# A change to a kernel

A Trainium2 kernel in raw Bass. Each change is traced through the code before it is run; then its result is given, and at the end why.

## The inputs

From the reference program:

~~~python
kernel_name = 'mk_audio_tower_d1_tok_audfeat512_r4_9cf363'
~~~

The reference program's inputs, by name, type and shape:

~~~text
x: float32 [64, 750, 2]
L0_tok_W: float32 [256, 128]
L0_tok_b: float32 [128]
L0_tok_gamma: float32 [128]
L0_tok_beta: float32 [128]
L0_attn_in_proj_w: float32 [384, 128]
L0_attn_in_proj_b: float32 [384]
L0_attn_out_proj_w: float32 [128, 128]
L0_attn_out_proj_b: float32 [128]
L0_attn_t: float32 [8]
L0_ffn_router_w: float32 [16, 128]
L0_ffn_gate_w: float32 [16, 128, 256]
L0_ffn_up_w: float32 [16, 128, 256]
L0_ffn_down_w: float32 [16, 256, 128]
~~~

## The kernel

This version passes the check below. Parts that the changes do not touch are left out, as marked.

~~~python
from contextlib import ExitStack
import numpy as np
import concourse.bass as bass
from concourse import mybir
F32 = mybir.dt.float32
U32 = mybir.dt.uint32
I32 = mybir.dt.int32
ALU = mybir.AluOpType
ACT = mybir.ActivationFunctionType
AX_X = mybir.AxisListType.X
P = 128
B = 64
S = 10
T = S // 2
D = 128
H = 8
DH = D // H
E = 16
F = 256
TOPK = 2
TOK = B * S
CHUNKS = S + 1
WROW = 2 * F + F
MAXB = TOK // P
NOV = (TOK * TOPK - E) // P
BLK = E + 1
ROWS = E * TOK
ROW = D + 3
TAIL = 4
NBUF = 4
FILL = 10
EPS_TOK = 1e-3
EPS_LN = 1e-5
FAR = -1e30
C_ID = 0
C_TRI = C_ID + P
C_ONE = C_TRI + P
# ... lines 38 to 44 stand in the diff
C_BLK = C_THR + MAXB - 1
C_DST = C_BLK + NOV
C_TOK = C_DST + TOPK * T
C_WQKV = C_TOK + T
C_WOUT = C_WQKV + 3 * D
C_WROUTE = C_WOUT + D
C_BQKV = C_WROUTE + E
C_END = C_BQKV + 3
def constants():
# ... lines 54 to 56 left out
    c[:, C_TRI:C_TRI + P] = p[:, None] < p[None, :]
    c[:, C_ONE:C_ONE + P] = 1.0
    c[:, C_HEAD + (S - 1) * H:C_HEAD + S * H] = (p[:, None] // DH == np.arange(H)[None, :]) * DH ** -0.5
    c[:, C_IOTA:C_IOTA + E] = np.arange(E)
# ... lines 61 to 63 left out
    c[0:2, C_DIST:C_DIST + T * S] = (-(q - np.arange(S)[None, None, :]) ** 2.0).reshape(2, T * S)
    c[:, C_HALF:C_HALF + T] = -0.5
    c[:, C_THR:C_THR + MAXB - 1] = P * np.arange(1, MAXB)
    c[:, C_BLK:C_BLK + NOV] = np.arange(NOV)
    dst = TOPK * np.arange(T)[None, :] + np.arange(TOPK)[:, None]
    c[:, C_DST:C_TOK] = dst.reshape(1, -1) + TOPK * T * p[:, None]
    c[:, C_TOK:C_WQKV] = P * np.arange(T)[None, :] + p[:, None]
    return c
def audio_tower(nc, first, rows_d, gb, t_head, table, toks, expert_w, out):
    with ExitStack() as ctx:
        def sb(name, shape, dt=F32):
            return ctx.enter_context(nc.sbuf_tensor(name, shape, dt))
        def sem(name):
            return ctx.enter_context(nc.semaphore(name))
        ps = ctx.enter_context(nc.psum_tensor("ps", [P, 8, 512], F32))
# ... lines 79 to 85 stand in the diff
        headT = sb("headT", [2, H])
        cst = sb("cst", [P, C_END])
        expW = sb("expW", [P, E * WROW])
        stats = sb("stats", [P, T, 6])
        mv = sb("mv", [P, T, 2])
# ... lines 91 to 102 stand in the diff
        bias = sb("bias", [2, T, S * H])
# ... lines 104 to 132 stand in the diff
        novi = sb("novi", [1, E])
        eom = sb("eom", [1, NOV, E])
        eov = sb("eov", [1, NOV, E])
# ... lines 136 to 156 left out
        disp = nc.dram_tensor("disp", [ROWS, ROW], F32).ap()
# ... lines 158 to 168 left out
        s_filled = sem("s_filled")
# ... lines 170 to 179 left out
        qk_ps = sem("qk_ps")
        k_ready = sem("k_ready")
        q_ready = sem("q_ready")
        v_ps = sem("v_ps")
        v_ready = sem("v_ready")
        bias_ready = sem("bias_ready")
        prod_first = sem("prod_first")
        prod_ready = sem("prod_ready")
        sT_ps = sem("sT_ps")
        sT_ready = sem("sT_ready")
        scores_ps = sem("scores_ps")
# ... lines 191 to 212 stand in the diff
        ctl_ready = sem("ctl_ready")
        s_disp = sem("s_disp")
        xs_in = [sem(f"xs_in{u}") for u in range(NBUF)]
# ... lines 216 to 233 left out
        yb_in = [sem(f"yb_in{n}") for n in range(2)]
        fin_ready = sem("fin_ready")
        s_out = sem("s_out")
# ... lines 237 to 267 stand in the diff
        def stream_ps(t):
            return ps[:, SCORES[t], 3 * P:3 * P + D]
        OVER_ROWS = 3
        def combined(t):
            return ps[:, (1, 5)[t // 4], (t % 4) * D:(t % 4 + 1) * D]
        block = ctx.enter_context(nc.Block())
        @block.sync
        def _(sp):
# ... lines 276 to 279 left out
            sp.dma_start(disp.rearrange("(p n r) c -> p n (r c)", p=P, r=FILL),
                         blank[:, :, :].rearrange("p r c -> p (r c)").unsqueeze(1)
                         .broadcast_to([P, ROWS // P // FILL, FILL * ROW])).then_inc(s_filled, 16)
# ... lines 283 to 287 left out
            sp.dma_start(ybuf.rearrange("(p n) c -> p n c", p=P),
                         zeros[:, :].unsqueeze(1).broadcast_to([P, TOPK * T, D])).then_inc(y_clear, 16)
            sp.wait_ge(s_disp, 16 * T * TOPK)
            for u in range(NBUF):
                sp.dma_start(xs[:, u, :], disp[u * TOK:u * TOK + P, :]).then_inc(xs_in[u], 16)
            with sp.Fori(1, E // NBUF) as g:
                for u in range(NBUF):
                    row = sp.snap((g * NBUF + u) * TOK)
                    sp.wait_ge(xs_used, g * NBUF + (u - NBUF + 1))
                    sp.dma_start(xs[:, u, :], disp[bass.ds(row, P), :]).then_inc(xs_in[u], 16)
            sp.wait_ge(ctl_ready, 1)
            n_over = sp.value_load(ctl[0:1, 0:1], min_val=0, max_val=NOV)
            row = sp.value_load(ctl[0:1, 1 + NOV:2 + NOV], min_val=0, max_val=ROWS // P - 1) * P
            sp.wait_ge(xs_used, E - NBUF + 1)
            sp.dma_start(xs[:, 0, :], disp[bass.ds(row, P), :]).then_inc(xs_in[0], 16)
# ... lines 303 to 307 left out
            with sp.If(n_over > 1):
                with sp.Fori(1, NOV) as i:
                    with sp.If(i < n_over):
                        row = sp.snap(sp.value_load(ctl[0:1, bass.ds(i + (1 + NOV), 1)],
                                                    min_val=0, max_val=ROWS // P - 1) * P)
                        sp.wait_ge(comb_ps, i + (TAIL - 1))
                        sp.dma_start(xs[:, 0, :], disp[bass.ds(row, P), :]).then_inc(xs_over, 16)
            sp.wait_ge(fin_ready, 1)
            sp.dma_start(out.rearrange("b (t r) d -> r b t d", r=2)[0], fin[0:B, :, :]).then_inc(s_out, 16)
            sp.wait_ge(s_out, 16 * 2)
        @block.gpsimd
        def _(pool):
            nc.gpsimd.memset(blank[:, :, :], 0.0).then_inc(s_blank, 1)
            pool.wait_ge(s_blank, 1)
            nc.gpsimd.memset(blank[:, :, D:ROW], float(4 * TOPK * TOK)).then_inc(s_blank, 1)
            pool.wait_ge(in_table, 16)
            def power(n, a, b):
                pool.wait_ge(var_ready, n)
                nc.gpsimd.tensor_tensor(rstd[:, a:b], mve[:, a:b], cst[:, C_HALF + a:C_HALF + b],
                                        ALU.pow).then_inc(rstd_ready, 1)
            for n in range(4):
                power(1 + n, *HALVES[n % 2])
            pool.wait_ge(in_ln, 16)
            pool.wait_ge(h_ready, 2)
            nc.gpsimd.tensor_tensor(hb[:, :, :], h[:, :, :], gbo[:, 2, :].unsqueeze(1).broadcast_to([P, T, D]),
# ... lines 333 to 373 stand in the diff
                    in_=ys[:, u, :], in_offset=None, bounds_check=TOPK * TOK - 1,
                    oob_is_err=False).then_inc(done, 16)
            pool.wait_ge(y_clear, 16)
            with pool.Fori(0, SENT_Y // NBUF) as g:
                for u in range(NBUF):
                    pool.wait_ge(y_ready, g * NBUF + (u + 1))
                    pool.sem_inc(y_taken, 1)
# ... lines 381 to 385 left out
        def _(act):
            act.wait_ge(tokB_clear, 1)
            act.dma_start(tokB[0:1, :], rows_d).then_inc(in_rows, 16)
# ... lines 389 to 444 stand in the diff
                nc.scalar.copy(xsT[:, b, :], ps[:, bank, 0:P]).then_inc(xsT_ready, 1)
                nc.scalar.copy(meta[:, bass.ds(e, 1), :].rearrange("p a c -> p (a c)"),
                               xs[:, src, D:ROW]).then_inc(xs_used, 1)
# ... lines 448 to 450 left out
            def take_result(b, n, e):
                act.wait_ge(y_ps, e + 1)
                nc.scalar.copy(yt[:, n, :], ps[:, RESULT[b], 0:D]).then_inc(yt_ready, 1)
# ... lines 454 to 476 left out
            act.dma_start(out.rearrange("b (t r) d -> r b t d", r=2)[1], fin[B:P, :, :]).then_inc(s_out, 16)
        @block.vector
        def _(dve):
            count = [0]
            def mark(ins):
                count[0] += 1
                ins.then_inc(dv, 1)
                return count[0]
            def need(step):
# ... lines 486 to 491 stand in the diff
            def centre(n, a, b):
                for t in range(a, b):
                    dve.wait_ge(proj_ps, t + 1)
                    got = mark(nc.vector.bn_stats(stats[:, t, :], ps[:, t, 0:D]))
                    if t > a:
                        need(aggregated)
                        mark(nc.vector.scalar_tensor_tensor(pg[:, t - 1, :], ps[:, t - 1, 0:D], mv[:, t - 1, 0:1],
                                                            gbo[:, 0, :], ALU.subtract, ALU.mult))
                    need(got)
                    aggregated = mark(nc.vector.bn_aggr(mv[:, t, :], stats[:, t, :]))
                need(aggregated)
                nc.vector.tensor_scalar(mve[:, a:b], mv[:, a:b, 1], EPS_TOK, None, ALU.add).then_inc(var_ready, 1)
                return mark(nc.vector.scalar_tensor_tensor(pg[:, b - 1, :], ps[:, b - 1, 0:D], mv[:, b - 1, 0:1],
                                                           gbo[:, 0, :], ALU.subtract, ALU.mult))
            def scale(n, a, b, centred):
# ... lines 507 to 512 left out
                nc.vector.sem_inc(h_ready, 1)
# ... lines 514 to 519 left out
                nc.vector.tensor_scalar(mve[:, a:b], mv[:, a:b, 1], EPS_LN, None, ALU.add).then_inc(var_ready, 1)
            def normal(n, a, b):
                dve.wait_ge(rstd_ready, n)
                for t in range(a, b):
                    nc.vector.tensor_scalar(xn[:, t, :], h[:, t, :], mv[:, t, 0:1], rstd[:, t:t + 1],
                                            ALU.subtract, ALU.mult).then_inc(xn_ready, 1)
# ... lines 526 to 536 left out
            need(mark(nc.vector.tensor_tensor(sig[:, 0, :], headT[:, :], headT[:, :], ALU.mult)))
            need(mark(nc.vector.scalar_tensor_tensor(sig[:, 1, :], sig[:, 0, :], 2.0, sig[:, 0, :],
                                                     ALU.mult, ALU.mult)))
            need(mark(nc.vector.tensor_scalar(sig[:, 2, :], sig[:, 1, :], 1e-37, None, ALU.max)))
            need(mark(nc.vector.reciprocal(sig[:, 3, :], sig[:, 2, :])))
            dve.wait_ge(in_table, 16)
            need(mark(nc.vector.tensor_tensor(
                bias[:, :, :].rearrange("r t (k h) -> r (t k) h", h=H),
                cst[0:2, C_DIST:C_DIST + T * S].unsqueeze(2).broadcast_to([2, T * S, H]),
                sig[:, 3, :].unsqueeze(1).broadcast_to([2, T * S, H]), ALU.mult)))
            nc.vector.tensor_scalar(bias[:, :, :], bias[:, :, :], FAR, None, ALU.max).then_inc(bias_ready, 1)
# ... lines 548 to 652 stand in the diff
            need(mark(nc.vector.tensor_tensor(ovm[:, :, :], chosen[:, :].unsqueeze(2).broadcast_to([1, E, MAXB - 1]),
                                              cst[0:1, C_THR:C_BLK].unsqueeze(1).broadcast_to([1, E, MAXB - 1]),
                                              ALU.is_gt)))
            need(mark(nc.vector.tensor_reduce(nov[:, :], ovm[:, :, :], AX_X, ALU.add)))
            need(mark(nc.vector.tensor_tensor_scan(novi[:, :], cst[0:1, C_ONE:C_ONE + E], nov[:, :], 0.0,
                                                   ALU.mult, ALU.add)))
            mark(nc.vector.tensor_copy(ctl[0:1, 0:1], novi[0:1, E - 1:E]))
            need(mark(nc.vector.tensor_tensor(
                eom[:, :, :], novi[0:1, :].unsqueeze(1).broadcast_to([1, NOV, E]),
                cst[0:1, C_BLK:C_BLK + NOV].unsqueeze(2).broadcast_to([1, NOV, E]), ALU.is_le)))
            mark(nc.vector.tensor_tensor(eov[:, :, :], eom[:, :, :], nov[0:1, :].unsqueeze(1)
                                         .broadcast_to([1, NOV, E]), ALU.mult))
            need(mark(nc.vector.tensor_reduce(eof[:, :], eom[:, :, :], AX_X, ALU.add)))
            mark(nc.vector.tensor_reduce(eob[:, :], eov[:, :, :], AX_X, ALU.add))
            need(mark(nc.vector.tensor_scalar(eof2[:, :], eof[:, :], float(E - 1), None, ALU.min)))
# ... lines 668 to 673 left out
            nc.vector.sem_inc(ctl_ready, 1)
            def gated(b, e):
                dve.wait_ge(sg_ready, e + 1)
                nc.vector.tensor_tensor(hid[:, b % 2, :], sg[:, b, :], ps[:, GATE[b], F:2 * F],
                                        ALU.mult).then_inc(hid_ready, 1)
# ... lines 679 to 682 left out
            def result(b, u, e):
                dve.wait_ge(y_ps, e + 1)
                nc.vector.tensor_copy(yi[:, u:u + 1], meta[:, bass.ds(e, 1), 0:1].rearrange("p a c -> p (a c)"))
                nc.vector.tensor_scalar(ys[:, u, :], ps[:, RESULT[b], 0:D],
                                        meta[:, bass.ds(e, 1), 1:2].rearrange("p a c -> p (a c)"), None,
                                        ALU.mult).then_inc(y_ready, 1)
# ... lines 689 to 694 left out
            def spread(n, e):
# ... lines 696 to 698 left out
                nc.vector.tensor_scalar(comb[:, n, :], iota[:, :], m[:, 2:3], m[:, 1:2],
                                        ALU.is_equal, ALU.mult).then_inc(comb_ready, 1)
# ... lines 701 to 715 left out
            dve.wait_ge(h2_ready, T)
# ... lines 717 to 730 left out
            need(summed)
            nc.vector.tensor_tensor(fin[:, 0:4, :], acc[:, 0:4, :],
                                    ps[:, 1, :].rearrange("p (t d) -> p t d", t=4), ALU.add)
            nc.vector.tensor_tensor(fin[:, 4, :], acc[:, 4, :], combined(4), ALU.add).then_inc(fin_ready, 1)
        @block.tensor
        def _(pe):
            mm = nc.tensor.matmul
            def keep_clock(n, bank=IDLE):
                for _ in range(n):
                    mm(ps[:, bank, 0:P], zeros[:, :], zeros[:, :], start=True, stop=True)
            pe.wait_ge(zeros_set, 1)
            keep_clock(8)
            pe.wait_ge(in_rows, 16)
# ... lines 744 to 755 stand in the diff
                nc.tensor.transpose(ps[:, t, P:2 * P], xn[:, t, :], ident).then_inc(xnT_ps, 1)
            def values(k):
                return mm(ps[:, VALUES + k // 4, (k % 4) * D:(k % 4 + 1) * D],
                          xnT[:, k, :, :].rearrange("p r b -> p (r b)"),
# ... lines 760 to 769 stand in the diff
            def scores(i, first=0, end=S):
                o = ps[0:S * H, SCORES[i], P:2 * P]
# ... lines 772 to 785 stand in the diff
                if end == S:
                    last.then_inc(sT_ps, 1)
            def scores_T(i):
# ... lines 789 to 866 stand in the diff
                nc.tensor.transpose(ps[:, bank, 0:P], xs[:, src, 0:D], ident).then_inc(xsT_ps, 1)
            def gate_up(b, e, w):
                pe.wait_ge(xsT_ready, e + 1)
                mm(ps[:, GATE[b], :], xsT[:, b, :], expW[:, bass.ds(w * WROW, 2 * F)],
                   start=True, stop=True).then_inc(g_ps, 1)
            def hidden_T(b, e):
                pe.wait_ge(hid_ready, e + 2)
                for c in range(2):
                    last = nc.tensor.transpose(ps[:, HID_T, c * P:(c + 1) * P],
                                               hid[:, b, c * P:(c + 1) * P], ident)
                last.then_inc(hidT_ps, 1)
            def down(b, e, w):
                pe.wait_ge(hidT_ready, e + 1)
                for c in range(2):
                    last = mm(ps[:, RESULT[b], 0:D], hidT[:, b, c, :],
                              expW[:, bass.ds(w * WROW + (2 * F + c * D), D)], start=(c == 0), stop=(c == 1))
                last.then_inc(y_ps, 1)
            def combine(n, made, first=False):
                pe.wait_ge(yt_ready, made)
                pe.wait_ge(comb_ready, made)
                for t in range(T):
                    last = mm(combined(t), comb[:, n, t * P:(t + 1) * P], yt[:, n, :], start=first and t % 4 == 0,
                              stop=True, skip_group_check=True)
                last.then_inc(comb_ps, 1)
# ... lines 891 to 934 left out
_ARGS = ["first", "rows", "gb", "t_head", "table", "toks", "expert_w"]
def kernel(x, L0_tok_W, L0_tok_b, L0_tok_gamma, L0_tok_beta, L0_attn_in_proj_w, L0_attn_in_proj_b,
           L0_attn_out_proj_w, L0_attn_out_proj_b, L0_attn_t, L0_ffn_router_w, L0_ffn_gate_w,
           L0_ffn_up_w, L0_ffn_down_w):
    import numpy as _np
# ... lines 940 to 942 left out
    a = _np.ascontiguousarray
    xf = _np.asarray(x).reshape(B, -1)[:, :CHUNKS * P]
    ex = [a(_np.asarray(L0_ffn_gate_w).transpose(1, 0, 2)),
          a(_np.asarray(L0_ffn_up_w).transpose(1, 0, 2)),
          a(_np.asarray(L0_ffn_down_w).reshape(E, 2, P, D).transpose(2, 0, 1, 3).reshape(P, E, 2 * D))]
    inb = _np.asarray(L0_attn_in_proj_b)
    x_t = xf.reshape(B, CHUNKS, P).transpose(2, 1, 0).reshape(P, CHUNKS * B)
# ... lines 950 to 956 stand in the diff
                                  _np.asarray(L0_ffn_router_w).T, inb.reshape(3, D).T], axis=1),
        "toks": _np.arange(TOK, dtype=_np.float32),
        "expert_w": _np.concatenate(ex, axis=2).reshape(P, E * WROW),
# ... lines 960 to 966 left out
    out = nc.dram_tensor("out_dram", (B, S, D), _mybir.dt.float32, kind="ExternalOutput").ap()
# ... lines 968 to 970 left out
~~~

## The check

Each version is built for the chip and then run in the instruction-level simulator with its race detector on. The run must end, and the outputs must be finite and agree with the reference within bounds. A version can fail by a data race, a semaphore race, a deadlock, NaN or inf, wrong values, a read of memory that it has not written, or a refusal by the build. The simulator fills memory that was never written with NaN and refuses most reads of bytes that still belong to an earlier tile. The race detector takes semaphore waits and drains, with what follows from them, as order. Queue order serves between TensorE's matmuls and transposes, except in the row-tile case below; on another engine it does not order a compute instruction's write after an earlier compute instruction's read, whatever the distance. It also counts as data races, when nothing orders them, two engines on one PSUM bank and 32-partition quadrant, reads included; two matmuls from different row tiles of one tiling mode into one bank and quadrant; and two Pool instructions in which different Q7 cores both read or both write the same 16 partitions, the cores being counted from each operand's start partition. A wait on an engine's compute instruction covers its earlier compute instructions. Most reads of SBUF or PSUM bytes last written under another tensor's name are refused, padding included.

## Change 1, to the kernel above

~~~diff
--- before.py
+++ after.py
@@ -38,7 +38,7 @@
 C_HEAD = C_ONE + P
 C_IOTA = C_HEAD + (2 * S - 1) * H
 C_EBASE = C_IOTA + E
-C_PAR = C_EBASE + E
+C_PAR = C_EBASE + TOPK * E
 C_DIST = C_PAR + P
 C_HALF = C_DIST + T * S
 C_THR = C_HALF + T
@@ -79,7 +79,7 @@
         xw = sb("xw", [P, CHUNKS * B + 2 * D])
         xT = xw[:, 0:CHUNKS * B]
         tokW = xw[:, CHUNKS * B:].rearrange("p (c d) -> p c d", c=2)
-        tokB = sb("tokB", [P, D])
+        tokB = sb("tokB", [P, 2 * D])
         ones = sb("ones", [P, P])
         zeros = sb("zeros", [P, P])
         gbo = sb("gbo", [P, 3, D])
@@ -91,12 +91,15 @@
         mve = sb("mve", [P, T])
         rstd = sb("rstd", [P, T])
         nmr = sb("nmr", [P, T])
+        lnv = sb("lnv", [P, T])
+        negm = sb("negm", [P, T])
+        eps = sb("eps", [P, 1])
         pg = sb("pg", [P, T, D])
         h = sb("h", [P, T, D])
         hb = sb("hb", [P, T, D])
         xn = sb("xn", [P, T, D])
         xnT = sb("xnT", [P, S, 2, B])
-        qT = sb("qT", [P, TOK])
+        qT = sb("qT", [P, P])
         kT = sb("kT", [P, TOK])
         actw = sb("actw", [1, 1])
         sig = sb("sig", [2, 4, H])
@@ -104,29 +107,23 @@
         prod = sb("prod", [P, T, S * P])
         sT = sb("sT", [S * H, T, P])
         mx = sb("mx", [P, 2, H])
-        sc = sb("sc", [P, 2, S * H])
-        ex = sb("ex", [P, 2, S * H])
         den = sb("den", [P, 2, H])
         rden = sb("rden", [P, 2, H])
         pn = sb("pn", [P, 2, S * H])
         v = sb("v", [P, S * D])
-        prodv = sb("prodv", [P, 2, S * D])
-        osum = sb("osum", [P, 2, D])
+        prodv = sb("prodv", [P, 3, S * D])
         oT = sb("oT", [P, T, P])
         h2 = sb("h2", [P, T, D])
         pay = sb("pay", [P, TOPK, T, ROW])
         x2T = sb("x2T", [P, T, P])
         top = sb("top", [P, T, 8])
         topi = sb("topi", [P, T, 8], U32)
-        idxf = sb("idxf", [P, T, TOPK])
         oh = sb("oh", [P, T, TOPK, E])
-        mask = sb("mask", [P, T, E])
-        cum = sb("cum", [P, T, E])
+        cum = sb("cum", [P, T, TOPK, E])
         chosen = sb("chosen", [1, E])
         ed = sb("ed", [P, T])
         ed1 = sb("ed1", [P, T])
-        spick = sb("spick", [P, T, TOPK, E])
-        slotf = sb("slotf", [P, T, TOPK])
+        spick = sb("spick", [P, T, TOPK, TOPK, E])
         slot = sb("slot", [P, T, TOPK], U32)
         ovm = sb("ovm", [1, E, MAXB - 1])
         nov = sb("nov", [1, E])
@@ -191,22 +188,23 @@
         sub_ready = sem("sub_ready")
         exp_ready = sem("exp_ready")
         pn_ready = sem("pn_ready")
+        wv_ready = sem("wv_ready")
         pv_ready = sem("pv_ready")
-        osum_ready = sem("osum_ready")
         o_ps = sem("o_ps")
         oT_ready = sem("oT_ready")
         a_ps = sem("a_ps")
-        pl = sem("pl")
+        al = sem("al")
         stats_ready = sem("stats_ready")
-        nmr_ready = sem("nmr_ready")
         x2_ready = sem("x2_ready")
         h2_ready = sem("h2_ready")
         x2T_ps = sem("x2T_ps")
         x2T_ready = sem("x2T_ready")
         lg_ps = sem("lg_ps")
         top_ready = sem("top_ready")
+        ed_made = sem("ed_made")
         ed_ready = sem("ed_ready")
-        mask_ready = sem("mask_ready")
+        oh_ready = sem("oh_ready")
+        cum_ready = sem("cum_ready")
         rank_ps = sem("rank_ps")
         cnt_ps = sem("cnt_ps")
         slot_ready = sem("slot_ready")
@@ -237,31 +235,32 @@
         ident = cst[:, C_ID:C_ID + P]
         outW = cst[:, C_WOUT:C_WOUT + D]
         routeW = cst[:, C_WROUTE:C_WROUTE + E]
-        SCORES = (0, 4, 5, 6, 7)
+        KEYS, VALUES, QUERIES = 0, 2, 6
+        SCORES = (5, 0, 4, 3, 6)
         HEADS, ROUTE = 1, 2
-        VALUES = 5
-        IDLE = 7
-        FREED = 3
-        SENT = (0, 1, 2, 4, 8, TOPK * T)
-        EARLY = 2
+        IDLE = 5
+        FREED = 7
+        ON_POOL = (0, 2)
         GATE, ROWS_T, HID_T, RESULT = (0, 1, 3, 4), 5, 6, (7, 2)
         FIRST_ROWS = (5, 6, 7)
         HALVES = ((0, 3), (3, T))
         SENT_Y = BLK - TAIL
-        def products(engine, i, a=0, b=S):
+        def products(engine, i, query, a=0, b=S):
             return engine.tensor_tensor(
                 prod[:, i, a * P:b * P].rearrange("p (k r b) -> p k r b", k=b - a, r=2),
-                qT[:, i * P:(i + 1) * P].rearrange("p (r b) -> p r b", r=2).unsqueeze(1)
-                .broadcast_to([P, b - a, 2, B]),
+                query.rearrange("p (r b) -> p r b", r=2).unsqueeze(1).broadcast_to([P, b - a, 2, B]),
                 kT[:, a * B:b * B].rearrange("p (k b) -> p k b", k=b - a).unsqueeze(2)
                 .broadcast_to([P, b - a, 2, B]), ALU.mult)
         def filled(t):
-            return cst[:, C_EBASE:C_EBASE + E] if t == 0 else cum[:, t - 1, :]
-        def weighted_values(engine, i):
+            return (cst[:, C_EBASE:C_EBASE + TOPK * E].rearrange("p (j e) -> p j e", j=TOPK) if t == 0
+                    else cum[:, t - 1, :, :])
+        def weights_of(i):
+            return ps[:, SCORES[i], 0:S * H]
+        def weighted_values(engine, i, weights):
             return engine.tensor_tensor(
-                prodv[:, i % 2, :].rearrange("p (n d) -> p n d", d=DH),
+                prodv[:, i % 3, :].rearrange("p (n d) -> p n d", d=DH),
                 v[:, :].rearrange("p (n d) -> p n d", d=DH),
-                pn[:, i % 2, :].unsqueeze(2).broadcast_to([P, S * H, DH]), ALU.mult)
+                weights.unsqueeze(2).broadcast_to([P, S * H, DH]), ALU.mult)
         def twice(t):
             return (xnT[:, 2 * t:2 * t + 2, :, :],
                     ps[:, t, P:2 * P].rearrange("p (r b) -> p r b", r=2).unsqueeze(2).broadcast_to([P, 2, 2, B]))
@@ -333,41 +332,18 @@
                                     ALU.add).then_inc(hb_ready, 1)
             pool.wait_ge(k_ready, 1)
             pool.wait_ge(q_ready, 1)
-            for i in range(EARLY, T):
-                products(nc.gpsimd, i).then_inc(prod_ready, 1)
-            def weigh(i):
-                pool.wait_ge(v_ready, 1)
-                pool.wait_ge(pn_ready, i + 1)
-                weighted_values(nc.gpsimd, i).then_inc(pv_ready, 1)
-            def dispatch(t, j):
-                if t == 0 and j == 0:
-                    pool.wait_ge(s_filled, 16)
+            products(nc.gpsimd, T - 1, qT[:, :]).then_inc(prod_ready, 1)
+            pool.wait_ge(v_ready, 1)
+            for n, i in enumerate(ON_POOL):
+                pool.wait_ge(pn_ready, n + 1)
+                weighted_values(nc.gpsimd, i, pn[:, n, :]).then_inc(pv_ready, 1)
+            pool.wait_ge(s_filled, 16)
+            for t in range(T):
                 pool.wait_ge(slot_ready, t + 1)
-                pool.wait_ge(x2_ready, TOPK * t + j + 1)
-                nc.gpsimd.indirect_dma_start(
-                    out=disp, out_offset=bass.IndirectOffsetOnAxis(ap=slot[:, t, j:j + 1], axis=0),
-                    in_=pay[:, j, t, :], in_offset=None).then_inc(s_disp, 16)
-            def scale_and_shift(t):
-                pool.wait_ge(stats_ready, t + 1)
-                nc.gpsimd.tensor_scalar(mve[:, t:t + 1], mv[:, t, 1:2], EPS_LN, None, ALU.add).then_inc(pl, 1)
-                pool.wait_ge(pl, 3 * t + 1)
-                nc.gpsimd.tensor_tensor(rstd[:, t:t + 1], mve[:, t:t + 1], cst[:, C_HALF + t:C_HALF + t + 1],
-                                        ALU.pow).then_inc(pl, 1)
-                pool.wait_ge(pl, 3 * t + 2)
-                nc.gpsimd.tensor_scalar(nmr[:, t:t + 1], mv[:, t, 0:1], rstd[:, t:t + 1], -1.0,
-                                        ALU.mult, ALU.mult).then_inc(pl, 1)
-                pool.wait_ge(pl, 3 * t + 3)
-                pool.sem_inc(nmr_ready, 1)
-            weigh(1)
-            sent = 0
-            for j in range(T + 1):
-                if j < T:
-                    scale_and_shift(j)
-                if j + 2 < T:
-                    weigh(j + 2)
-                for n in range(sent, SENT[j]):
-                    dispatch(n // TOPK, n % TOPK)
-                sent = SENT[j]
+                for j in range(TOPK):
+                    nc.gpsimd.indirect_dma_start(
+                        out=disp, out_offset=bass.IndirectOffsetOnAxis(ap=slot[:, t, j:j + 1], axis=0),
+                        in_=pay[:, j, t, :], in_offset=None).then_inc(s_disp, 16)
             def scatter(u, done):
                 nc.gpsimd.indirect_dma_start(
                     out=ybuf, out_offset=bass.IndirectOffsetOnAxis(ap=yi[:, u:u + 1], axis=0),
@@ -389,56 +365,79 @@
             act.dma_start(gbo[:, :, :].rearrange("p a d -> p (a d)"), gb.partition_broadcast(P)).then_inc(in_ln, 16)
             act.dma_start(cst[:, :], table).then_inc(in_table, 16)
             act.wait_ge(ones_set, 1)
+            nc.scalar.preload_act_table_set("natural_log_exp_and_others")
             nc.scalar.activation(actw[:, :], ones[0:1, 0:1], ACT.Exp)
             act.wait_ge(in_table, 16)
             for t in range(0, T, 2):
                 act.wait_ge(xnT_ps, t + 1)
                 nc.scalar.copy(*twice(t)).then_inc(xnT_even, 1)
             act.wait_ge(qk_ps, 1)
-            nc.scalar.activation(kT[:, :], ps[:, 0:2, :].rearrange("p a b -> p (a b)")[:, 0:TOK],
+            nc.scalar.activation(kT[:, :], ps[:, KEYS:KEYS + 2, :].rearrange("p a b -> p (a b)")[:, 0:TOK],
                                  ACT.Identity, bias=cst[:, C_BQKV + 1:C_BQKV + 2]).then_inc(k_ready, 1)
+            act.wait_ge(qk_ps, 2)
+            nc.scalar.copy(qT[:, :], ps[:, QUERIES + 1, 0:P]).then_inc(q_ready, 1)
             act.wait_ge(v_ps, 1)
             nc.scalar.copy(v[:, :], ps[:, VALUES:VALUES + 3, :].rearrange("p a b -> p (a b)")[:, 0:S * D]
                            ).then_inc(v_ready, 1)
-            def exponent(i):
-                act.wait_ge(sub_ready, i + 1)
-                nc.scalar.activation(ex[:, i % 2, :], sc[:, i % 2, :], ACT.Exp).then_inc(exp_ready, 1)
             def take_scores(i):
                 act.wait_ge(sT_ps, i + 1)
                 nc.scalar.copy(sT[:, i, :], ps[0:S * H, SCORES[i], P:2 * P]).then_inc(sT_ready, 1)
-            def normalised(t, n):
-                act.wait_ge(nmr_ready, t + 1)
-                nc.scalar.activation(pay[:, n, t, 0:D], stream_ps(t), ACT.Identity,
+            def exponent(i):
+                act.wait_ge(sub_ready, i + 1)
+                nc.scalar.activation(weights_of(i), weights_of(i), ACT.Exp).then_inc(exp_ready, 1)
+            def take_heads(i):
+                act.wait_ge(o_ps, i + 1)
+                nc.scalar.activation(oT[:, i, :], ps[:, HEADS, (i % 2) * P:(i % 2 + 1) * P], ACT.Identity,
+                                     bias=cst[:, C_BQKV + 2:C_BQKV + 3]).then_inc(oT_ready, 1)
+            def normalised(t):
+                act.wait_ge(stats_ready, t + 1)
+                nc.scalar.activation(lnv[:, t:t + 1], mv[:, t, 1:2], ACT.Ln, bias=eps[:, :]).then_inc(al, 1)
+                nc.scalar.activation(negm[:, t:t + 1], mv[:, t, 0:1], ACT.Copy, scale=-1.0)
+                act.wait_ge(al, 3 * t + 1)
+                nc.scalar.activation(rstd[:, t:t + 1], lnv[:, t:t + 1], ACT.Exp, scale=-0.5).then_inc(al, 1)
+                act.wait_ge(al, 3 * t + 2)
+                nc.scalar.activation(nmr[:, t:t + 1], negm[:, t:t + 1], ACT.Copy,
+                                     scale=rstd[:, t:t + 1]).then_inc(al, 1)
+                act.wait_ge(al, 3 * t + 3)
+                nc.scalar.activation(pay[:, 0, t, 0:D], stream_ps(t), ACT.Identity,
                                      bias=nmr[:, t:t + 1], scale=rstd[:, t:t + 1]).then_inc(x2_ready, 1)
-            for i in range(2):
+            def take_normal(t):
+                act.wait_ge(x2T_ps, t + 1)
+                nc.scalar.copy(x2T[:, t, :], ps[:, ROUTE, 0:P]).then_inc(x2T_ready, 1)
+            def odds(t):
+                act.wait_ge(top_ready, t + 1)
+                nc.scalar.activation(ed[:, t:t + 1], top[:, t, 0:1], ACT.Exp, bias=top[:, t, 1:2],
+                                     scale=-1.0).then_inc(ed_made, 1)
+                act.wait_ge(ed_made, t + 1)
+                nc.scalar.activation(ed1[:, t:t + 1], ed[:, t:t + 1], ACT.Identity,
+                                     bias=ones[:, 0:1]).then_inc(ed_ready, 1)
+            for i in range(3):
                 take_scores(i)
                 exponent(i)
-            take_scores(2)
-            for j in range(T + 1):
-                t = j - 1
-                if j >= 1:
-                    normalised(t, 0)
-                    nc.scalar.copy(h2[:, t, :], stream_ps(t)).then_inc(h2_ready, 1)
-                if j == 2:
-                    exponent(4)
-                if j < T:
-                    act.wait_ge(o_ps, j + 1)
-                    nc.scalar.activation(oT[:, j, :], ps[:, HEADS, 0:P], ACT.Identity,
-                                         bias=cst[:, C_BQKV + 2:C_BQKV + 3]).then_inc(oT_ready, 1)
-                if j == 1:
-                    exponent(3)
-                if j >= 1:
-                    act.wait_ge(x2T_ps, t + 1)
-                    nc.scalar.copy(x2T[:, t, :], ps[:, ROUTE, 0:P]).then_inc(x2T_ready, 1)
-                    normalised(t, 1)
-                if j == 0:
-                    exponent(2)
-                if j + 3 < T:
-                    take_scores(j + 3)
-                if j >= 1:
-                    act.wait_ge(top_ready, t + 1)
-                    nc.scalar.activation(ed[:, t:t + 1], top[:, t, 0:1], ACT.Exp, bias=top[:, t, 1:2],
-                                         scale=-1.0).then_inc(ed_ready, 1)
+            take_heads(0)
+            take_scores(3)
+            take_heads(1)
+            exponent(3)
+            normalised(0)
+            take_normal(0)
+            take_scores(4)
+            take_heads(2)
+            odds(0)
+            exponent(4)
+            normalised(1)
+            take_normal(1)
+            take_heads(3)
+            odds(1)
+            normalised(2)
+            take_heads(4)
+            take_normal(2)
+            odds(2)
+            for t in range(3, T):
+                normalised(t)
+                take_normal(t)
+                odds(t)
+            for t in range(T):
+                nc.scalar.copy(h2[:, t, :], stream_ps(t)).then_inc(h2_ready, 1)
             nc.scalar.activation(actw[:, :], ones[0:1, 0:1], ACT.Silu)
             def take_rows(b, src, e, bank=ROWS_T):
                 act.wait_ge(xsT_ps, e + 1)
@@ -486,6 +485,7 @@
                 dve.wait_ge(dv, step)
             nc.vector.memset(tokB[:, :], 0.0).then_inc(tokB_clear, 1)
             nc.vector.memset(zeros[:, :], 0.0).then_inc(zeros_set, 1)
+            nc.vector.memset(eps[:, :], EPS_LN)
             nc.vector.memset(ones[:, :], 1.0).then_inc(ones_set, 1)
             nc.vector.memset(ctl[:, :], 0).then_inc(hid_ready, 1)
             dve.wait_ge(in_ln, 16)
@@ -548,105 +548,95 @@
             nc.vector.tensor_copy(pay[:, :, :, D], cst[:, C_DST:C_TOK].rearrange("p (j t) -> p j t", j=TOPK))
             nc.vector.tensor_copy(pay[:, :, :, D + 2], cst[:, C_TOK:C_WQKV].unsqueeze(1).broadcast_to([P, TOPK, T]))
             dve.wait_ge(qk_ps, 2)
-            nc.vector.tensor_scalar(qT[:, :], ps[:, 2:4, :].rearrange("p a b -> p (a b)")[:, 0:TOK],
-                                    cst[:, C_BQKV:C_BQKV + 1], None, ALU.add).then_inc(q_ready, 1)
             dve.wait_ge(k_ready, 1)
-            dve.wait_ge(q_ready, 1)
-            for i in range(EARLY):
-                for a in range(0, S, S // 2):
-                    products(nc.vector, i, a, a + S // 2).then_inc(prod_first, 1)
+            def multiply(i, a, b):
+                products(nc.vector, i, ps[:, QUERIES, i * P:(i + 1) * P], a, b).then_inc(prod_first, 1)
             def minus_max(i):
                 b = i % 2
                 dve.wait_ge(scores_ps, i + 1)
-                s = ps[:, SCORES[i], 0:S * H].rearrange("p (k h) -> p k h", h=H)
+                s = weights_of(i).rearrange("p (k h) -> p k h", h=H)
                 need(mark(nc.vector.tensor_reduce(mx[:, b, :], s.rearrange("p k h -> p h k"), AX_X, ALU.max)))
-                nc.vector.tensor_tensor(
-                    sc[:, b, :].rearrange("p (k h) -> p k h", h=H), s,
-                    mx[:, b, :].unsqueeze(1).broadcast_to([P, S, H]), ALU.subtract).then_inc(sub_ready, 1)
+                nc.vector.tensor_tensor(s, s, mx[:, b, :].unsqueeze(1).broadcast_to([P, S, H]),
+                                        ALU.subtract).then_inc(sub_ready, 1)
+            def softmax(i):
+                b = i % 2
+                dve.wait_ge(exp_ready, i + 1)
+                s = weights_of(i).rearrange("p (k h) -> p k h", h=H)
+                need(mark(nc.vector.tensor_reduce(den[:, b, :], s.rearrange("p k h -> p h k"), AX_X, ALU.add)))
+                need(mark(nc.vector.reciprocal(rden[:, b, :], den[:, b, :])))
+                inverse = rden[:, b, :].unsqueeze(1).broadcast_to([P, S, H])
+                if i in ON_POOL:
+                    nc.vector.tensor_tensor(pn[:, ON_POOL.index(i), :].rearrange("p (k h) -> p k h", h=H), s, inverse,
+                                            ALU.mult).then_inc(pn_ready, 1)
+                else:
+                    need(mark(nc.vector.tensor_tensor(s, s, inverse, ALU.mult)))
+            def weigh(i):
+                dve.wait_ge(v_ready, 1)
+                if i >= 3:
+                    dve.wait_ge(o_ps, i - 2)
+                weighted_values(nc.vector, i, weights_of(i)).then_inc(wv_ready, 1)
             def stream_stats(t):
                 dve.wait_ge(a_ps, t + 1)
                 need(mark(nc.vector.bn_stats(stats[:, t, :], stream_ps(t))))
                 nc.vector.bn_aggr(mv[:, t, :], stats[:, t, :]).then_inc(stats_ready, 1)
-            def softmax_and_slots(i, t):
-                soft, place = i < T, t >= 0
-                if place:
-                    dve.wait_ge(ed_ready, t + 1)
-                    one = mark(nc.vector.tensor_scalar(ed1[:, t:t + 1], ed[:, t:t + 1], 1.0, None, ALU.add))
-                if soft:
-                    b = i % 2
-                    dve.wait_ge(exp_ready, i + 1)
-                    total = mark(nc.vector.tensor_reduce(den[:, b, :], ex[:, b, :].rearrange("p (k h) -> p h k", h=H),
-                                                         AX_X, ALU.add))
-                if place:
-                    need(one)
-                    best = mark(nc.vector.reciprocal(pay[:, 0, t, D + 1:D + 2], ed1[:, t:t + 1]))
-                    dve.wait_ge(rank_ps, t + 1)
-                    picked = mark(nc.vector.tensor_tensor(
-                        spick[:, t, :, :], oh[:, t, :, :],
-                        ps[:, SCORES[t], 2 * P:2 * P + E].unsqueeze(1).broadcast_to([P, TOPK, E]), ALU.mult))
-                if soft:
-                    need(total)
-                    inverse = mark(nc.vector.reciprocal(rden[:, b, :], den[:, b, :]))
-                if place:
-                    need(best)
-                    mark(nc.vector.tensor_tensor(pay[:, 1, t, D + 1:D + 2], ed[:, t:t + 1], pay[:, 0, t, D + 1:D + 2],
-                                                 ALU.mult))
-                    need(picked)
-                    row = mark(nc.vector.tensor_reduce(slotf[:, t, :], spick[:, t, :, :], AX_X, ALU.add))
-                if soft:
-                    need(inverse)
-                    nc.vector.tensor_tensor(
-                        pn[:, b, :].rearrange("p (k h) -> p k h", h=H),
-                        ex[:, b, :].rearrange("p (k h) -> p k h", h=H),
-                        rden[:, b, :].unsqueeze(1).broadcast_to([P, S, H]), ALU.mult).then_inc(pn_ready, 1)
-                if place:
-                    mark(nc.vector.tensor_tensor(cum[:, t, :], filled(t), mask[:, t, :], ALU.add))
-                    need(row)
-                    nc.vector.tensor_copy(slot[:, t, :], slotf[:, t, :]).then_inc(slot_ready, 1)
-            def weigh(i):
-                dve.wait_ge(v_ready, 1)
-                dve.wait_ge(pn_ready, i + 1)
-                return mark(weighted_values(nc.vector, i))
-            def sum_keys(i):
-                nc.vector.tensor_reduce(osum[:, i % 2, :], prodv[:, i % 2, :].rearrange("p (k c) -> p c k", k=S),
-                                        AX_X, ALU.add).then_inc(osum_ready, 1)
             def route(i):
                 dve.wait_ge(lg_ps, i + 1)
                 lg = ps[:, ROUTE, P:P + E]
                 nc.vector.max(top[:, i, :], lg).then_inc(top_ready, 1)
                 dve.wait_ge(top_ready, i + 1)
                 need(mark(nc.vector.max_index(topi[:, i, :], top[:, i, :], lg)))
-                need(mark(nc.vector.tensor_copy(idxf[:, i, :], topi[:, i, 0:TOPK])))
+                nc.vector.tensor_tensor(
+                    oh[:, i, :, :], cst[:, C_IOTA:C_IOTA + E].unsqueeze(1).broadcast_to([P, TOPK, E]),
+                    topi[:, i, 0:TOPK].unsqueeze(2).broadcast_to([P, TOPK, E]), ALU.is_equal).then_inc(oh_ready, 1)
+                dve.wait_ge(x2_ready, i + 1)
+                nc.vector.tensor_copy(pay[:, 1, i, 0:D], pay[:, 0, i, 0:D])
+            def slots(t):
+                dve.wait_ge(oh_ready, t + 1)
+                if t >= 1:
+                    dve.wait_ge(cum_ready, t)
+                nc.vector.tensor_tensor(cum[:, t, :, :], filled(t), oh[:, t, :, :], ALU.add).then_inc(cum_ready, 1)
+                dve.wait_ge(ed_ready, t + 1)
+                need(mark(nc.vector.reciprocal(pay[:, 0, t, D + 1:D + 2], ed1[:, t:t + 1])))
+                nc.vector.tensor_tensor(pay[:, 1, t, D + 1:D + 2], ed[:, t:t + 1], pay[:, 0, t, D + 1:D + 2], ALU.mult)
+                dve.wait_ge(rank_ps, t + 1)
+                rank = ps[:, SCORES[t], 2 * P:2 * P + TOPK * E].rearrange("p (j e) -> p j e", j=TOPK)
                 need(mark(nc.vector.tensor_tensor(
-                    oh[:, i, :, :], cst[:, C_IOTA:C_IOTA + E].unsqueeze(1).broadcast_to([P, TOPK, E]),
-                    idxf[:, i, :].unsqueeze(2).broadcast_to([P, TOPK, E]), ALU.is_equal)))
-                nc.vector.tensor_tensor(mask[:, i, :], oh[:, i, 0, :], oh[:, i, 1, :], ALU.add).then_inc(mask_ready, 1)
+                    spick[:, t, :, :, :], oh[:, t, :, :].unsqueeze(2).broadcast_to([P, TOPK, TOPK, E]),
+                    rank.unsqueeze(1).broadcast_to([P, TOPK, TOPK, E]), ALU.mult)))
+                nc.vector.tensor_reduce(slot[:, t, :], spick[:, t, :, :, :].rearrange("p j i e -> p j (i e)"),
+                                        AX_X, ALU.add).then_inc(slot_ready, 1)
+            for i in range(3):
+                multiply(i, 0, S // 2)
+                multiply(i, S // 2, S)
             minus_max(0)
-            softmax_and_slots(0, -1)
-            weighted = weigh(0)
+            multiply(3, 0, S // 2)
+            softmax(0)
+            multiply(3, S // 2, S)
             minus_max(1)
-            for j in range(T + 2):
-                if j < T:
-                    if j == 0:
-                        need(weighted)
-                    else:
-                        dve.wait_ge(pv_ready, j)
-                    sum_keys(j)
-                if j == 1:
-                    minus_max(3)
-                if j == 0:
-                    softmax_and_slots(1, -1)
-                    minus_max(2)
-                else:
-                    softmax_and_slots(j + 2, j - 2)
-                if j < T:
-                    stream_stats(j)
-                if j == 0:
-                    softmax_and_slots(2, -1)
-                if 1 <= j <= T:
-                    route(j - 1)
-                if j >= 1 and j + 3 < T:
-                    minus_max(j + 3)
+            softmax(1)
+            weigh(1)
+            minus_max(2)
+            softmax(2)
+            stream_stats(0)
+            minus_max(3)
+            stream_stats(1)
+            softmax(3)
+            weigh(3)
+            route(0)
+            minus_max(4)
+            slots(0)
+            softmax(4)
+            weigh(4)
+            stream_stats(2)
+            route(1)
+            slots(1)
+            stream_stats(3)
+            route(2)
+            stream_stats(4)
+            slots(2)
+            for t in range(3, T):
+                route(t)
+                slots(t)
             dve.wait_ge(cnt_ps, 1)
             cnt = ps[0:1, ROUTE, P + 2 * E:P + 3 * E]
             need(mark(nc.vector.tensor_tensor(chosen[:, :], cnt, cst[0:1, C_EBASE:C_EBASE + E], ALU.subtract)))
@@ -744,12 +734,15 @@
             pe.wait_ge(ones_set, 1)
             pe.wait_ge(in_first, 16)
             for t in range(T):
-                mm(ps[:, t, 0:D], ones[:, :], tokB[:, :], start=True, stop=False)
+                mm(ps[:, t, 0:D], ones[:, :], tokB[:, 0:D], start=True, stop=False)
                 for c in range(2):
                     a = (2 * t + c) * B
                     last = mm(ps[:, t, 0:D], xT[:, a:a + P], tokW[:, c, :], start=False, stop=(c == 1))
                 last.then_inc(proj_ps, 1)
-            keep_clock(24)
+            for a, n in ((0, 4), (4, 1)):
+                mm(ps[:, QUERIES + a // 4, 0:n * P], tokB[:, D:2 * D],
+                   ones[:, :].unsqueeze(1).broadcast_to([P, n, P]), start=True, stop=False)
+            keep_clock(19)
             pe.wait_ge(in_table, 16)
             for t in range(T):
                 pe.wait_ge(xn_ready, t + 1)
@@ -760,10 +753,10 @@
                           cst[:, C_WQKV + 2 * D:C_WQKV + 3 * D], start=True, stop=True)
             pe.wait_ge(xnT_even, 3)
             pe.wait_ge(xnT_odd, 2)
-            for n, part in enumerate((1, 0)):
+            for part, bank in ((1, KEYS), (0, QUERIES)):
                 w = cst[:, C_WQKV + part * D:C_WQKV + (part + 1) * D]
-                mm(ps[:, 2 * n, :], w, xnT[:, 0:8, 0, :], start=True, stop=True)
-                mm(ps[:, 2 * n + 1, 0:TOK - 512], w, xnT[:, 8:S, 0, :], start=True, stop=True).then_inc(qk_ps, 1)
+                mm(ps[:, bank, :], w, xnT[:, 0:8, 0, :], start=(part == 1), stop=True)
+                mm(ps[:, bank + 1, 0:TOK - 512], w, xnT[:, 8:S, 0, :], start=(part == 1), stop=True).then_inc(qk_ps, 1)
             for k in range(S):
                 last = values(k)
             last.then_inc(v_ps, 1)
@@ -772,14 +765,15 @@
                 if first == 0:
                     if i == 0:
                         pe.wait_ge(bias_ready, 1)
+                    if i == 1:
                         pe.wait_ge(k_ready, 1)
                     if i == 2:
                         pe.wait_ge(v_ready, 1)
                     mm(o, bias[:, i, :], cst[0:2, C_PAR:C_PAR + P], start=True, stop=False)
-                    if i >= EARLY:
-                        pe.wait_ge(prod_ready, i + 1 - EARLY)
+                    if i == T - 1:
+                        pe.wait_ge(prod_ready, 1)
                 for k in range(first, end):
-                    if i < EARLY and k % (S // 2) == 0:
+                    if i < T - 1 and k % (S // 2) == 0:
                         pe.wait_ge(prod_first, 2 * i + k // (S // 2) + 1)
                     w = C_HEAD + (S - 1 - k) * H
                     last = mm(o, cst[:, w:w + S * H], prod[:, i, k * P:(k + 1) * P], start=False, stop=(k == S - 1))
@@ -789,78 +783,84 @@
                 pe.wait_ge(sT_ready, i + 1)
                 nc.tensor.transpose(ps[:, SCORES[i], 0:S * H], sT[:, i, :],
                                     cst[0:S * H, C_ID:C_ID + S * H]).then_inc(scores_ps, 1)
-            def heads_T(i):
-                pe.wait_ge(osum_ready, i + 1)
-                nc.tensor.transpose(ps[:, HEADS, 0:P], osum[:, i % 2, :], ident).then_inc(o_ps, 1)
-            def stream(i):
+            def sum_keys(i):
+                if i in ON_POOL:
+                    pe.wait_ge(pv_ready, ON_POOL.index(i) + 1)
+                else:
+                    pe.wait_ge(wv_ready, max(1, i - 1))
+                if i >= 2:
+                    pe.wait_ge(oT_ready, i - 1)
+                for k in range(S):
+                    last = mm(ps[:, HEADS, (i % 2) * P:(i % 2 + 1) * P], prodv[:, i % 3, k * P:(k + 1) * P], ident,
+                              is_transpose=True, start=(k == 0), stop=(k == S - 1))
+                last.then_inc(o_ps, 1)
+            def project(i):
                 if i == 0:
                     pe.wait_ge(hb_ready, 1)
-                pe.wait_ge(sub_ready, i + 1)
                 mm(stream_ps(i), ident, hb[:, i, :], start=True, stop=False)
-            def project(i):
                 pe.wait_ge(oT_ready, i + 1)
                 mm(stream_ps(i), oT[:, i, :], outW, start=False, stop=True).then_inc(a_ps, 1)
             def normal_T(i):
-                pe.wait_ge(x2_ready, TOPK * i + 1)
+                pe.wait_ge(x2_ready, i + 1)
                 nc.tensor.transpose(ps[:, ROUTE, 0:P], pay[:, 0, i, 0:D], ident).then_inc(x2T_ps, 1)
             def logits(i):
                 pe.wait_ge(x2T_ready, i + 1)
                 mm(ps[:, ROUTE, P:P + E], x2T[:, i, :], routeW, start=True, stop=True).then_inc(lg_ps, 1)
-            def first_rows(i):
+            def ranks(i):
+                o = ps[:, SCORES[i], 2 * P:2 * P + TOPK * E]
                 if i >= 1:
-                    pe.wait_ge(slot_ready, i)
-                pe.wait_ge(x2_ready, TOPK * (i + 1))
-                mm(ps[:, SCORES[i], 2 * P:2 * P + E], cst[:, C_ONE:C_ONE + P], filled(i), start=True, stop=False)
-            def ranks(i):
-                o = ps[:, SCORES[i], 2 * P:2 * P + E]
-                pe.wait_ge(mask_ready, i + 1)
-                mm(o, cst[:, C_TRI:C_TRI + P], mask[:, i, :], start=False, stop=True).then_inc(rank_ps, 1)
+                    pe.wait_ge(cum_ready, i)
+                mm(o, cst[:, C_ONE:C_ONE + P], filled(i).rearrange("p j e -> p (j e)"), start=True, stop=False)
+                pe.wait_ge(oh_ready, i + 1)
+                mm(o, cst[:, C_TRI:C_TRI + P], oh[:, i, :, :].rearrange("p j e -> p (j e)"),
+                   start=False, stop=True).then_inc(rank_ps, 1)
             scores(0)
-            scores(1, 0, 1)
+            scores(1, 0, 2)
             scores_T(0)
-            scores(1, 1, S)
-            scores(2, 0, 3)
+            scores(1, 2, S)
+            scores(2, 0, 2)
             scores_T(1)
-            scores(2, 3, S)
-            scores(3, 0, 4)
+            scores(2, 2, S)
+            scores(3, 0, 2)
             scores_T(2)
-            for j in range(T + 1):
-                if j < T:
-                    stream(j)
-                if j >= 2:
-                    keep_clock(3, FREED)
-                if j < T:
-                    heads_T(j)
-                if j == 0:
-                    scores(3, 4, 6)
-                if j >= 1:
-                    normal_T(j - 1)
-                if j == 1:
-                    scores(4, 5, 7)
-                if j >= 2:
-                    keep_clock(1, FREED)
-                if j < T:
-                    project(j)
-                if j >= 1:
-                    logits(j - 1)
-                if j == 1:
-                    scores(4, 7, 8)
-                if j == 0:
-                    scores(3, 6, S)
-                    scores(4, 0, 5)
-                    scores_T(3)
-                if j == 1:
-                    scores(4, 8, S)
-                    scores_T(4)
-                if j >= 1:
-                    first_rows(j - 1)
-                    if j >= 2:
-                        keep_clock(3, FREED)
-                    ranks(j - 1)
-            pe.wait_ge(slot_ready, T)
-            mm(ps[:, ROUTE, P + 2 * E:P + 3 * E], cst[:, C_ONE:C_ONE + P], filled(T),
-               start=True, stop=True).then_inc(cnt_ps, 1)
-            keep_clock(16)
+            scores(3, 2, 6)
+            sum_keys(0)
+            scores(3, 6, S)
+            project(0)
+            sum_keys(1)
+            scores(4, 0, 2)
+            scores_T(3)
+            project(1)
+            scores(4, 2, 5)
+            normal_T(0)
+            scores(4, 5, 8)
+            logits(0)
+            scores(4, 8, S)
+            sum_keys(2)
+            scores_T(4)
+            ranks(0)
+            project(2)
+            normal_T(1)
+            logits(1)
+            sum_keys(3)
+            project(3)
+            ranks(1)
+            sum_keys(4)
+            normal_T(2)
+            logits(2)
+            project(4)
+            ranks(2)
+            for t in range(3, T):
+                normal_T(t)
+                logits(t)
+                ranks(t)
+            pe.wait_ge(cum_ready, T)
+            for j in range(TOPK):
+                last = mm(ps[:, ROUTE, P + 2 * E:P + 3 * E], cst[:, C_ONE:C_ONE + P], filled(T)[:, j, :],
+                          start=(j == 0), stop=(j == TOPK - 1))
+            last.then_inc(cnt_ps, 1)
+            keep_clock(16, FREED)
+            pe.wait_ge(h2_ready, T)
             pe.wait_ge(in_expert, 16 * (E // NBUF))
             def rows_T(src, e, landed, count, bank=ROWS_T):
                 pe.wait_ge(landed, count)
@@ -950,7 +950,7 @@
     tok_w = _np.asarray(L0_tok_W).reshape(2, P, D).transpose(1, 0, 2).reshape(P, 2 * D)
     data = {
         "first": _np.concatenate([x_t, tok_w], axis=1),
-        "rows": _np.asarray(L0_tok_b).reshape(1, D),
+        "rows": _np.concatenate([_np.asarray(L0_tok_b), inb[:D]]).reshape(1, 2 * D),
         "gb": _np.concatenate([_np.asarray(v) for v in (L0_tok_gamma, L0_tok_beta, L0_attn_out_proj_b)]),
         "t_head": _np.asarray(L0_attn_t),
         "table": _np.concatenate([constants(), _np.asarray(L0_attn_in_proj_w).T, _np.asarray(L0_attn_out_proj_w).T,
~~~

### Trace

1. Hunks in order.
- Constants: `C_EBASE` region doubles to `TOPK * E`.
- Tensors: `tokB` is [P, 2D] and `qT` is [P, P]. `lnv`, `negm` and `eps` are new. `sc`, `ex`, `osum`, `idxf`, `mask` and `slotf` go. `prodv` has 3 slots, and `cum` and `spick` gain a j axis.
- Semaphores: `wv_ready`, `al`, `ed_made`, `oh_ready` and `cum_ready` come in. `osum_ready`, `pl`, `nmr_ready` and `mask_ready` go.
- Banks: KEYS 0-1, VALUES 2-4, QUERIES 6-7, `SCORES = (5, 0, 4, 3, 6)`, HEADS 1, ROUTE 2, IDLE 5, FREED 7.
- Pool: one product, two weighings, then dispatches.
- ACT: softmax exponent in PSUM, the whole scale and shift, and `h2` copies moved to the end.
- DVE: products from PSUM, in-place softmax, new `slots`.
- PE: query bias by matmul, key sum by ten transposes, ranks over [P, 32].
- Host: `rows` is 2D long.

2. Query bias. `mm(ps[:, QUERIES + a // 4, 0:n * P], tokB[:, D:2 * D], ones..., start=True, stop=False)` puts bias d in every column, since only row 0 of `tokB` is nonzero. It writes 512 columns of bank 6 and 128 of bank 7. `keep_clock(19)` uses bank 5, and the transposes use banks 0-4. The query matmuls with `start=False` therefore add onto set bits. This closes.

3. Bank 6 holds queries 0-3 and later scores 4. Can `scores(4, 0, 2)` overwrite a query still being read? `scores(3, 2, 6)` waits at k=5 for `prod_first` 2*3+1+1 = 8, the last `multiply(3, S // 2, S)`. It comes earlier on PE, so this closes. ACT's read of bank 7 reaches PE through `q_ready`, Pool and `prod_ready` 1.

4. Reuse of banks 0 to 4. Bank 0 is written by `scores(1)` after `k_ready`, and bank 4 by `scores(2)` after `v_ready`. Banks 3, 1 and 2 come later on PE. Bank 5 had only PE writes.

5. In-place softmax. For i=0, `minus_max` reduces, waits, subtracts in bank 5 and raises `sub_ready` 1. ACT's Exp waits for it, and DVE resumes at `exp_ready` 1. Each vector instruction has one PSUM tensor and writes fp32. `mx[:, 0]` is rewritten in `minus_max(2)` after `exp_ready` 1, which follows the old read. `rden[:, 0]` is rewritten in `softmax(2)` after later `need` waits. Both WARs close.

6. `prodv` slots. `weigh(3)` rewrites slot 0 after `o_ps` 1, and `weigh(4)` rewrites slot 1 after `o_ps` 2. Pool's i=2 takes slot 2 fresh.

7. HEADS bank 1. May `sum_keys(1)` write while ACT reads `take_heads(0)`? `project(0)` stands before it and waits for `oT_ready` 1. `project(1)` guards i=2, `project(2)` guards i=3 and `project(3)` guards i=4. The key sum relies on fp32 transposes accumulating. The Trainium skill's PSUM page says that 1- and 2-byte transposes never accumulate and that an fp32 transpose sets its bits. It does not state the fp32 addition outright, so a small doubt remains.

8. Deadlock walk. PE `project(0)` needs `oT_ready` 1, then `o_ps` 1, `pv_ready` 1 and `pn_ready` 1, all earlier work. `exponent(3)` needs `minus_max(3)`, after `stream_stats(0)`, and `a_ps` 1 comes from `project(0)`. ACT `take_scores(4)` needs `scores(4, 8, S)`, after `logits(0)`, whose `x2T_ready` 1 is already given. `slots(0)` needs `odds(0)`, placed before `exponent(4)`, and `ranks(0)`, after `scores_T(4)`. `take_heads(4)` needs `sum_keys(4)`: `wv_ready` 3 and `oT_ready` 3, both earlier. For t=3 and 4 the chain is linear. No cycle appears.

9. ROUTE bank 2. `normal_T(1)` follows `ranks(0)`, which waits for `oh_ready` 1, after both DVE reads of the logits. `normal_T(2)` follows `ranks(1)`, and t=3, 4 likewise. ACT's x2T copy ends before `logits(i)`. This closes.

10. Stream write. `project(i)` opens bank SCORES[i] after `sum_keys(i)`, whose `pv_ready` or `wv_ready` wait follows the last DVE use of the weights (pv 1, wv 1, pv 2, wv 2, wv 3). This closes too. `ranks(t)` follows `normal_T(t)`, which waits for `x2_ready` t+1, so ACT's `normalised(t)` read is complete.

11. The moved `h2` copies also read those banks. Formerly each copy lay between the two `x2_ready` increments, and `first_rows` waited for `TOPK * (i + 1)`, so the copy was over before rank writes. That wait is gone. The new loop is `for t in range(T): nc.scalar.copy(h2[:, t, :], stream_ps(t))`, with no wait inside. Does the ACT work before it cover the rank accesses? The last waits are `x2T_ps` 5, `top_ready` 5 and `ed_made` 5. `top_ready` 5 comes from `route(4)`, after `slots(3)`, so banks 5, 0, 4 and 3 are past all rank writes and reads.

12. Bank 6, t=4, remains. PE `ranks(4)` writes `ps[:, 6, 256:288]` after `logits(4)`; its second matmul waits for `oh_ready` 5, later than `top_ready` 5. No ACT wait reaches `rank_ps` 5. In the other direction, `ranks(4)` waits only for `cum_ready` 4 and `oh_ready` 5, neither of which follows the copy. DVE's `spick` product in `slots(4)` waits for `ed_ready` 5 and `rank_ps` 5, then reads bank 6, while ACT goes from that same `ed_ready` 5 into the copies. `pe.wait_ge(h2_ready, T)` comes only after `cnt_ps`, too late. So ACT's read of bank 6, all quadrants, is unordered with a PE write and a DVE read. Disjoint columns do not help: the PSUM page of the Trainium skill treats access by two engines to one bank and quadrant as a collision, reads included.

13. Remaining places. `eps` is set before `ones_set`. `nmr` waits for `al` 3t+2, which covers `negm`. Lines 61-63, among them the fill of `C_EBASE`, are left out; if the second half is zero, the sum over i and e gives base plus ranks. `tensor_reduce` into the U32 `slot` may meet a builder check; nothing printed decides it. Dispatch reads of `pay` follow `slot_ready` t+1.

14. Weighing. The bank 6 overlap lacks a happens-before path in either direction, whatever the timing. The U32 reduce and fp32 transpose accumulation are only doubts. The forecast is a data race at the `h2` copy of tile 4.

Verdict before the run: it fails with a data race (chance of passing: 10 in 100).

### Result

The version was refused by the build.

~~~text
ValueError: Not accumulating in float32! This might be a precision bug. Fix or silence `with nc.allow_low_precision(reason=...):`
  line 968, in kernel: audio_tower(nc, *args, out)
  line 477, in audio_tower: @block.vector
  line 627, in _: slots(0)
  line 606, in slots: nc.vector.tensor_reduce(slot[:, t, :], spick[:, t, :, :, :].rearrange("p j i e -> p j (i e)"),
~~~

## Trying a fix

The build refuses the `tensor_reduce` in `slots(0)`: "Not accumulating in float32". Its output `slot` is declared `U32`, while step 13 left that check undecided. The change removed `slotf` and the converting copy, so the add over `TOPK * E` = 32 products per row ends in an integer tensor. The repair must reduce into an fp32 tensor, wait for that, and then copy into `slot`, with `slot_ready` on the copy. No other printed reduce added by the change has an integer output: `mx` and `den` take the default F32.

Steps 11 and 12 name a second fault that the refusal hides: the `h2` copy of tile 4 in bank 6. ACT must wait for `slot_ready` `T` first, because that follows both `ranks(4)` and the `spick` read.

~~~diff
--- before.py
+++ after.py
@@ -125,4 +125,5 @@
         ed1 = sb("ed1", [P, T])
         spick = sb("spick", [P, T, TOPK, TOPK, E])
+        slotf = sb("slotf", [P, T, TOPK])
         slot = sb("slot", [P, T, TOPK], U32)
         ovm = sb("ovm", [1, E, MAXB - 1])
@@ -437,4 +438,5 @@
                 take_normal(t)
                 odds(t)
+            act.wait_ge(slot_ready, T)
             for t in range(T):
                 nc.scalar.copy(h2[:, t, :], stream_ps(t)).then_inc(h2_ready, 1)
@@ -604,6 +606,8 @@
                     spick[:, t, :, :, :], oh[:, t, :, :].unsqueeze(2).broadcast_to([P, TOPK, TOPK, E]),
                     rank.unsqueeze(1).broadcast_to([P, TOPK, TOPK, E]), ALU.mult)))
-                nc.vector.tensor_reduce(slot[:, t, :], spick[:, t, :, :, :].rearrange("p j i e -> p j (i e)"),
-                                        AX_X, ALU.add).then_inc(slot_ready, 1)
+                need(mark(nc.vector.tensor_reduce(slotf[:, t, :],
+                                                  spick[:, t, :, :, :].rearrange("p j i e -> p j (i e)"),
+                                                  AX_X, ALU.add)))
+                nc.vector.tensor_copy(slot[:, t, :], slotf[:, t, :]).then_inc(slot_ready, 1)
             for i in range(3):
                 multiply(i, 0, S // 2)
~~~

The sum now ends in fp32, and the copy to `U32` is the form used before the change. `slotf` adds 40 bytes per partition. The new ACT wait cannot close a cycle: `slots(4)` needs only `ed_ready` 5 and `rank_ps` 5, and neither depends on `h2`. The PE block was not built yet, so the accumulating fp32 transposes of `sum_keys` and the left-out fill of `C_EBASE` remain the main risks. Chance of passing: 77 in 100.

The patched version passed the check.

The run confirms the two repairs together; it was in the simulator, not on a chip. No run tested the `slot_ready` wait alone, so the race in bank 6 is not proven.

The patch cures the refusal and gives up the fused reduce and conversion. The wait also holds tiles 0 to 3; it could stand before tile 4's copy alone.

"needs only" is false: `slots(4)` also waits for `oh_ready` 5 and `cum_ready` 4. "The repair must reduce into an fp32 tensor" is too strong: the message also offers `nc.allow_low_precision`.

## Why change 1 failed

The builder's own rule decides the case: outside `nc.allow_low_precision`, a `tensor_reduce` with `ALU.add` must end in float32. Before the change, an F32 tensor and a converting `nc.vector.tensor_copy` met it.

The values were likely in no danger. If the left-out lines that fill `C_EBASE` give each expert's first row once, each sum is a whole row number below ROWS = 16 * 640 = 10240, and the Trainium skill's VectorE page says that computation is fp32 internally and exact for integers below 2^24.

On a chip. The build refuses this version, so no program exists and nothing reaches a chip.

The trace in hindsight. Step 13 reached the right instruction but closed it with "nothing printed decides it". The U32 declaration, the `ALU.add` reduce and the deleted `slotf` were all printed, and the check's description names refusals by the build. The float32 accumulation rule itself was not printed before the run, so the doubt was sound but was given too little weight. A build refusal precedes any simulated race, so step 14 ranked the two in the wrong order, and its forecast of a data race was false.

The race of step 12 is not what the message reports, and no run reached it: the failing version was not built, and in the patched version the copies wait for `slot_ready` 5, which follows the rank accesses. By the printed lines it is likely real. The doubt of step 7 about fp32 transpose accumulation did not come true in the simulator, since the patched version keeps those transposes and passes.

To carry over. When a change brings in an add reduction or gives one another output, compare the output's declared dtype with the builder's float32 accumulation rule, and look for `allow_low_precision` around it. Rank such a build refusal ahead of any race, since the build comes first.
